# A change to a kernel

A Trainium2 kernel in Tile for eight cores. Each change is traced through the code before it is run; then its result is given, and at the end why.

## The inputs

From the reference program:

~~~python
kernel_name = 'mk_xattn_ffn_d1_seqx_r4_8b2873'
~~~

The reference program's inputs, by name, type and shape, before any split over the cores:

~~~text
x: bfloat16 [32, 128, 256]
ctx_768: bfloat16 [32, 128, 192]
L0_xattn_Wq: bfloat16 [256, 256]
L0_xattn_bq: bfloat16 [256]
L0_xattn_Wk: bfloat16 [192, 256]
L0_xattn_bk: bfloat16 [256]
L0_xattn_Wv: bfloat16 [192, 256]
L0_xattn_bv: bfloat16 [256]
L0_xattn_Wo: bfloat16 [256, 256]
L0_xattn_bo: bfloat16 [256]
L0_ffn_clip_x: bfloat16 [1]
L0_ffn_clip_down: bfloat16 [1]
L0_ffn_w_gate: bfloat16 [704, 256]
L0_ffn_w_up: bfloat16 [704, 256]
L0_ffn_w_down: bfloat16 [256, 704]
~~~

## The kernel

This version passes the check below.

~~~python
import numpy as np
from concourse.libnrt import get_dma_mask_from_physical, logical_to_physical_core_id
import concourse.tile as tile
from concourse import bass, mybir
F32 = mybir.dt.float32
BF16 = mybir.dt.bfloat16
I8 = mybir.dt.int8
AF = mybir.ActivationFunctionType
OP = mybir.AluOpType
AX = mybir.AxisListType
ET = mybir.EngineType
GROUPS = [list(range(8))]
B, T, C, CK, H, D, I = 4, 128, 256, 192, 16, 16, 704
NT = B * T
IR = I // 8
HR = C // 8
ITILES = [(t, 128) for t in range(5)] + [(5, 64)]
MAGIC = 12582912.0
EPS = 1e-5
def input_shard_spec():
    ax = ("core_a", "core_b", "hbm")
    return {
        "x": (ax, None, None),
        "ctx_768": (ax, None, None),
        "L0_ffn_w_gate": (ax, None),
        "L0_ffn_w_up": (ax, None),
        "L0_ffn_w_down": (ax, None),
    }
def kernel(tc, ins, outs):
    nc = tc.nc
    out = outs[0]
    from contextlib import ExitStack
    V, A, P, PE = nc.vector, nc.scalar, nc.gpsimd, nc.tensor
    with ExitStack() as es:
        cst = es.enter_context(tc.sbuf_pool(name="cst", bufs=1))
        sb = es.enter_context(tc.sbuf_pool(name="sb", bufs=1))
        wk = es.enter_context(tc.sbuf_pool(name="wk", bufs=3))
        es.enter_context(tc.manual_schedule(engines={ET.PE, ET.Activation, ET.DVE, ET.Pool, ET.SP}))
        xt = [cst.tile([128, 2, C], BF16, name=f"xt{h}") for h in range(2)]
        ct = [cst.tile([128, 2, CK], BF16, name=f"ct{h}") for h in range(2)]
        wq = cst.tile([128, 2, C], BF16, name="wq")
        bq = cst.tile([1, C], BF16, name="bq")
        wk_ = cst.tile([97, 2, C], BF16, name="wk_")
        wv_ = cst.tile([97, 2, C], BF16, name="wv_")
        wo = cst.tile([128, 2, C], BF16, name="wo")
        bo = cst.tile([128, C], BF16, name="bo")
        clips = cst.tile([1, 2], BF16, name="clips")
        wgu = cst.tile([IR, 2, C], BF16, name="wgu")
        wd = cst.tile([HR, I], BF16, name="wd")
        V.memset(bo[:], 0.0)
        A.dma_start(out=ct[0][:], in_=ins["ctx_768"][0:2].rearrange("b q c -> q b c"))
        nc.sync.dma_start(out=xt[0][:], in_=ins["x"][0:2].rearrange("b q c -> q b c"))
        nc.sync.dma_start(out=xt[1][:], in_=ins["x"][2:4].rearrange("b q c -> q b c"))
        A.dma_start(out=wk_[0:96, :, :], in_=ins["L0_xattn_Wk"].rearrange("(t p) n -> p t n", p=96))
        nc.sync.dma_start(out=wk_[96:97, 1, :], in_=ins["L0_xattn_bk"][None, :])
        nc.sync.dma_start(out=wq[:], in_=ins["L0_xattn_Wq"].rearrange("(t p) n -> p t n", p=128))
        nc.sync.dma_start(out=bq[:], in_=ins["L0_xattn_bq"][None, :])
        nc.sync.dma_start(out=wv_[0:96, :, :], in_=ins["L0_xattn_Wv"].rearrange("(t p) n -> p t n", p=96))
        nc.sync.dma_start(out=wv_[96:97, 1, :], in_=ins["L0_xattn_bv"][None, :])
        nc.sync.dma_start(out=ct[1][:], in_=ins["ctx_768"][2:4].rearrange("b q c -> q b c"))
        nc.sync.dma_start(out=wo[:], in_=ins["L0_xattn_Wo"].rearrange("(t p) n -> p t n", p=128))
        nc.sync.dma_start(out=bo[0:1, :], in_=ins["L0_xattn_bo"][None, :])
        A.preload_act_table_set("natural_log_exp_and_others")
        ident = cst.tile([128, 128], BF16, name="ident")
        identf = cst.tile([128, 128], F32, name="identf")
        mask = cst.tile([128, 2], F32, name="mask")
        warm = cst.tile([128, 512], BF16, name="warm")
        eps_t = cst.tile([128, 1], F32, name="eps_t")
        ones_b = cst.tile([1, 256], BF16, name="ones_b")
        ones_k = cst.tile([128, 128], BF16, name="ones_k")
        cT = sb.tile([97, 2, NT], BF16, name="cT")
        Va = sb.tile([128, B, H, D + 1], BF16, name="Va")
        P.memset(ident[:], 0.0)
        P.affine_select(ident[:], ident[:], [[-1, 128]], OP.not_equal, 1.0, 0, 1)
        V.memset(warm[:], 0.0)
        V.memset(cT[96:97, :, :], 1.0)
        V.memset(eps_t[:], EPS)
        V.memset(ones_b[:], 1.0)
        P.memset(ones_k[:], 1.0)
        V.tensor_reduce(
            mask[:], ident[:].rearrange("p (g a e) -> p a g e", g=4, a=2), AX.XY, OP.add
        )
        P.memset(Va[:, :, :, D : D + 1], 1.0)
        P.dma_start(out=wgu[:, 0, :], in_=ins["L0_ffn_w_gate"][:, :])
        P.dma_start(out=wgu[:, 1, :], in_=ins["L0_ffn_w_up"][:, :])
        P.dma_start(out=wd[:], in_=ins["L0_ffn_w_down"][:, :])
        P.dma_start(out=clips[:, 0:1], in_=ins["L0_ffn_clip_x"][None, :])
        P.dma_start(out=clips[:, 1:2], in_=ins["L0_ffn_clip_down"][None, :])
        P.tensor_copy(identf[:], ident[:])
        xn = sb.tile([128, B, C], BF16, name="xn")
        xnT = sb.tile([128, 2, NT], BF16, name="xnT")
        QT = sb.tile([128, 2, NT], BF16, name="QT")
        Km = sb.tile([128, 2, 2, NT], BF16, name="Km")
        st1 = sb.tile([128, B, 6], F32, name="st1")
        mv1 = sb.tile([128, B, 2], F32, name="mv1")
        rs1 = sb.tile([128, B], F32, name="rs1")
        qb = sb.tile([128, 2], F32, name="qb")
        kraw = sb.tile([128, 2, 2 * T], BF16, name="kraw")
        def rstd_of(rs, mv):
            A.activation(rs, mv, AF.Ln, bias=eps_t[:])
            A.activation(rs, rs, AF.Exp, scale=-0.5)
        x1 = sb.tile([128, B, C], F32, name="x1")
        xn2 = sb.tile([128, B, C], F32, name="xn2")
        amx = sb.tile([128, B + 1], F32, name="amx")
        wdq = sb.tile([HR, I], BF16, name="wdq")
        msg = sb.tile([128, 4, IR], BF16, name="msg")
        msgd = sb.tile([128, 6, HR], BF16, name="msgd")
        ev = sb.tile([128, 4, 8, IR], BF16, name="ev")
        evd = sb.tile([128, 8, 6, HR], BF16, name="evd")
        P.memset(msgd[:], 0.0)
        krow = cst.tile([1, 2, 128], F32, name="krow")
        xq = sb.tile([128, 2, NT], BF16, name="xq")
        xq8 = sb.tile([128, 2, NT], I8, name="xq8")
        xTs = sb.tile([128, 2, 2 * T], F32, name="xTs")
        hT = sb.tile([128, 6, NT], BF16, name="hT")
        amh = sb.tile([128, 2, 6], F32, name="amh")
        V.memset(amh[:], 0.0)
        V.memset(hT[64:128, 5, :], 0.0)
        psA = es.enter_context(tc.psum_pool(name="psA", bufs=1))
        if True:
            def ps(shape, dt, name, tag, bufs):
                return psA.tile(shape, dt, name=name, tag=tag, bufs=bufs)
            misc = lambda shape, dt, name: ps(shape, dt, name, "misc", 1)
            def warm_up(n, w, cols=512):
                for _ in range(n):
                    PE.matmul(w[:, 0:cols], lhsT=warm[:, 0:128], rhs=warm[:, 0:cols], start=True, stop=True)
            def ctx_T(h):
                p = misc([96, 2, 2 * T], BF16, "cps")
                for bb in range(2):
                    for kt in range(2):
                        PE.transpose(p[:, kt, bb * T : (bb + 1) * T], ct[h][:, bb, kt * 96 : (kt + 1) * 96], ident[:])
                A.copy(cT[0:96, :, h * 256 : (h + 1) * 256], p[:])
            def k_mm(h, p, t):
                hs = slice(h * 256, (h + 1) * 256)
                cs = slice(t * 128, (t + 1) * 128)
                PE.matmul(p, lhsT=wk_[0:96, 0, cs], rhs=cT[0:96, 0, hs], start=True, stop=False)
                PE.matmul(p, lhsT=wk_[:, 1, cs], rhs=cT[:, 1, hs], start=False, stop=True)
            def k_evac(h, p, t, par, act):
                o = Km[:, t, par, h * 256 : (h + 1) * 256]
                if act:
                    A.activation(o, p, AF.Copy, scale=mask[:, par : par + 1])
                else:
                    V.tensor_scalar(o, p, mask[:, par : par + 1], None, OP.mult)
            def v_mm(h):
                p = misc([128, 2, C], F32, "vps")
                for bb in range(2):
                    ts = slice((2 * h + bb) * T, (2 * h + bb + 1) * T)
                    PE.matmul(p[:, bb, :], lhsT=cT[0:96, 0, ts], rhs=wv_[0:96, 0, :], start=True, stop=False)
                    PE.matmul(p[:, bb, :], lhsT=cT[:, 1, ts], rhs=wv_[:, 1, :], start=False, stop=True)
                A.copy(Va[:, 2 * h : 2 * h + 2, :, 0:D], p[:].rearrange("p b (h d) -> p b h d", d=D))
            def ln1_stats(h, bb):
                V.bn_stats(st1[:, 2 * h + bb, :], xt[h][:, bb, :])
                V.bn_aggr(mv1[:, 2 * h + bb, :], st1[:, 2 * h + bb, :])
            def ln1_rstd(h):
                rstd_of(rs1[:, 2 * h : 2 * h + 2], mv1[:, 2 * h : 2 * h + 2, 1])
            def x_T(h, p, kt):
                for bb in range(2):
                    PE.transpose(p[:, bb * T : (bb + 1) * T], xn[:, 2 * h + bb, kt * 128 : (kt + 1) * 128], ident[:])
            def q_bias():
                p = ps([128, 2], F32, "qbp", "ST", 3)
                for t in range(2):
                    PE.matmul(p[:, t : t + 1], lhsT=bq[:, t * 128 : (t + 1) * 128], rhs=ones_b[:, 0:1], start=True, stop=True)
                V.tensor_scalar(qb[:], p[:], 0.25, None, OP.mult)
            def q_mm(h, p, t):
                hs = slice(h * 256, (h + 1) * 256)
                cs = slice(t * 128, (t + 1) * 128)
                for kt in range(2):
                    PE.matmul(p, lhsT=wq[:, kt, cs], rhs=xnT[:, kt, hs], start=kt == 0, stop=kt == 1)
            U = {}
            def rows(u):
                b, r = divmod(u, 4)
                return slice(b * T, (b + 1) * T), slice(32 * r, 32 * r + 32)
            def scores(us, ut):
                mms = [[], []]
                for u in us:
                    U[u] = {"S": ps([128, 4, T], F32, "S", "S", 2)}
                for u in ut:
                    U[u]["ST"] = ps([128, 4, T], F32, "ST", "ST", 3)
                for t in range(2):
                    for u in us:
                        ts, rs_ = rows(u)
                        mms[t].append((U[u]["S"][:, 2 * t : 2 * t + 2, :], QT[rs_, t, ts], Km[rs_, t, :, ts], dict(start=True, stop=True)))
                    for j in (2 * t, 2 * t + 1):
                        for u in ut:
                            ts, rs_ = rows(u)
                            mms[t].append((
                                U[u]["ST"][:, j, :], Km[rs_, j // 2, j % 2, ts], QT[rs_, j // 2, ts],
                                dict(start=j == 0, stop=False, skip_group_check=True),
                            ))
                for o, l, r_, kw in mms[0] + mms[1]:
                    PE.matmul(o, lhsT=l, rhs=r_, **kw)
            def S_max(u):
                m = wk.tile([128, 4], BF16, name="m", bufs=4)
                V.tensor_reduce(m[:], U[u]["S"][:], AX.X, OP.max, negate=True)
                U[u]["m"] = m
            def m_mm(u):
                ST, m = U[u]["ST"], U[u]["m"]
                for j in range(4):
                    PE.matmul(
                        ST[:, j, :], lhsT=m[:, j : j + 1].to_broadcast([128, 128]), rhs=ident[:],
                        start=False, stop=True, skip_group_check=True,
                    )
            def exp(u):
                PT = wk.tile([128, 4, T], BF16, name="PT", bufs=4)
                A.activation(PT[:], U[u]["ST"][:], AF.Exp)
                U[u]["PT"] = PT
            O, X = {}, {}
            def PV(u):
                b, r = divmod(u, 4)
                if r == 0:
                    O[b] = ps([128, H, D + 1], F32, "O", "O", 2)
                for j in range(4):
                    h = 8 * (j // 2) + 2 * r + (j % 2)
                    PE.matmul(O[b][:, h, :], lhsT=U[u]["PT"][:, j, :], rhs=Va[:, b, h, :], start=True, stop=True)
            def c1_rec(b):
                rec = wk.tile([128, H, 1], F32, name="rec")
                V.reciprocal(rec[:], O[b][:, :, D : D + 1])
                X.setdefault(b, {})["rec"] = rec
            def c1_mul(b):
                On = wk.tile([128, H, D], BF16, name="On")
                V.tensor_tensor(On[:], O[b][:, :, 0:D], X[b]["rec"][:].to_broadcast([128, H, D]), OP.mult)
                X[b]["On"] = On
            def c2(b):
                p = ps([128, 2, T], BF16, "oT_ps", *(("misc", 1) if b < 2 else ("O", 2)))
                oT = wk.tile([128, 2, T], BF16, name="oT")
                On = X[b]["On"][:].rearrange("p h d -> p (h d)")
                for t in range(2):
                    PE.transpose(p[:, t, :], On[:, t * 128 : (t + 1) * 128], ident[:])
                A.copy(oT[:], p[:])
                X[b]["oT"] = oT
            def c3a(b):
                xp = ps([128, C], F32, "xp", *(("misc", 1) if b < 2 else ("S", 2)))
                PE.matmul(xp[:], lhsT=ident[:], rhs=xt[b // 2][:, b % 2, :], start=True, stop=False)
                PE.matmul(xp[:], lhsT=ones_k[:], rhs=bo[:], start=False, stop=False)
                X.setdefault(b, {})["xp"] = xp
            def c3b(b):
                for t in range(2):
                    PE.matmul(X[b]["xp"][:], lhsT=X[b]["oT"][:, t, :], rhs=wo[:, t, :], start=False, stop=t == 1)
            def c4_stats(b):
                X[b]["st"] = wk.tile([128, 6], F32, name="st2")
                V.bn_stats(X[b]["st"][:], x1[:, b, :] if b == 0 else X[b]["xp"][:])
            def c4_aggr(b):
                X[b]["mv"] = wk.tile([128, 2], F32, name="mv2")
                V.bn_aggr(X[b]["mv"][:], X[b]["st"][:])
            def c4_copy(b):
                A.copy(x1[:, b, :], X[b]["xp"][:])
            def c4_rstd(b):
                rs2 = wk.tile([128, 1], F32, name="rs2")
                rstd_of(rs2[:], X[b]["mv"][:, 1:2])
                X[b]["rs"] = rs2
            def c4_nb(b):
                nb2 = wk.tile([128, 1], F32, name="nb2")
                P.tensor_scalar(nb2[:], X[b]["mv"][:, 0:1], -1.0, X[b]["rs"][:], OP.mult, OP.mult)
                X[b]["nb"] = nb2
            def c4_xn2(b):
                P.tensor_scalar(xn2[:, b, :], x1[:, b, :], X[b]["rs"][:], X[b]["nb"][:], OP.mult, OP.add)
            def c4_max(b):
                V.tensor_reduce(amx[:, b : b + 1], xn2[:, b, :], AX.X, OP.max, apply_absolute_value=True)
            W = {}
            am = wk.tile([IR, 3], F32, name="am_w", bufs=1)
            sc = wk.tile([IR, 3], F32, name="sc_w", bufs=1)
            inv = wk.tile([IR, 3], F32, name="inv_w", bufs=1)
            V.memset(am[:], 1.0)
            def w_absmax_gu():
                V.tensor_reduce(am[:, 0:2], wgu[:], AX.X, OP.max, apply_absolute_value=True)
            def w_absmax_d():
                V.tensor_reduce(am[0:HR, 2:3], wd[:], AX.X, OP.max, apply_absolute_value=True)
            def w_scale(c):
                V.tensor_scalar(sc[:, c], am[:, c], 1.0 / 127.0, None, OP.mult)
            def w_inv(c):
                V.reciprocal(inv[:, c], sc[:, c])
            GU, DN = slice(0, 2), slice(2, 3)
            gq = sb.tile([IR, 2, C], BF16, name="gq")
            def w_quant():
                for g in range(2):
                    tmp = wk.tile([IR, C], F32, name="tmp_gu", bufs=2)
                    P.tensor_scalar(tmp[:], wgu[:, g, :], inv[:, g : g + 1], MAGIC, OP.mult, OP.add)
                    P.tensor_scalar(gq[:, g, :], tmp[:], -MAGIC, sc[:, g : g + 1], OP.add, OP.mult)
            def w_quant_d():
                tmp = wk.tile([HR, I], F32, name="tmp_d", bufs=1)
                P.tensor_scalar(tmp[:], wd[:], inv[0:HR, 2:3], MAGIC, OP.mult, OP.add)
                P.tensor_scalar(wdq[:], tmp[:], -MAGIC, sc[0:HR, 2:3], OP.add, OP.mult)
            def w_T():
                p = misc([128, 4, IR], BF16, "wps")
                for g in range(2):
                    for kt in range(2):
                        PE.transpose(p[:, 2 * g + kt, :], gq[:, g, kt * 128 : (kt + 1) * 128], ident[0:IR, 0:IR])
                A.copy(msg[:], p[:])
            def w_Td():
                p = misc([128, 6, HR], BF16, "wpd")
                for t, n in ITILES:
                    PE.transpose(p[0:n, t, :], wdq[:, t * 128 : t * 128 + n], ident[0:HR, 0:HR])
                A.copy(msgd[:, 0:5, :], p[:, 0:5, :])
                A.copy(msgd[0:64, 5, :], p[0:64, 5, :])
            def w_send():
                with tc.collective(replica_groups=GROUPS, shared_outs=[ev[:], evd[:]], sems=2) as cc:
                    r0, r1 = cc.sems
                    inc = cc.remote_dma_broadcast_einops(ev[:], msg[:], remote_sem=r0, repeat="R p g f -> S p g R f")
                    incd = cc.remote_dma_broadcast_einops(evd[:], msgd[:], remote_sem=r1, repeat="R p t f -> S p R t f")
                    cc.wait_inc(r0, inc, acquire=[ev[:]])
                    cc.wait_inc(r1, incd, acquire=[evd[:]])
            def bn1(b):
                V.bn_stats(st1[:, b, :], xt[b // 2][:, b % 2, :])
            def ag1(b):
                V.bn_aggr(mv1[:, b, :], st1[:, b, :])
            def xn1(b):
                V.tensor_scalar(xn[:, b, :], xt[b // 2][:, b % 2, :], mv1[:, b, 0:1], rs1[:, b : b + 1], OP.subtract, OP.mult)
            wps = ps([128, 512], F32, "warmp", "ST", 3)
            warm_up(6, wps)
            cp = [ps([96, 2 * T], BF16, "cps", "O", 2) for _ in range(2)]
            for kt in range(2):
                for bb in range(2):
                    PE.transpose(cp[kt][:, bb * T : (bb + 1) * T], ct[0][:, bb, kt * 96 : (kt + 1) * 96], ident[:])
            warm_up(1, wps)
            ln1_stats(0, 0)
            ln1_stats(0, 1)
            ln1_rstd(0)
            bn1(2)
            A.copy(cT[0:96, 0, 0:256], cp[0][:])
            V.tensor_copy(cT[0:96, 1, 0:256], cp[1][:])
            xn1(0)
            xn1(1)
            bn1(3)
            kp = [ps([128, 2 * T], F32, "kps", "S", 2) for _ in range(2)]
            k_mm(0, kp[0][:], 0)
            xp_ = [ps([128, 2 * T], BF16, "xps", "O", 2) for _ in range(2)]
            x_T(0, xp_[0], 0)
            x_T(0, xp_[1], 1)
            k_mm(0, kp[1][:], 1)
            k_evac(0, kp[0][:], 0, 0, True)
            V.tensor_copy(xnT[:, 0, 0:256], xp_[0][:])
            q_bias()
            A.copy(xnT[:, 1, 0:256], xp_[1][:])
            k_evac(0, kp[0][:], 0, 1, True)
            k_evac(0, kp[1][:], 1, 0, False)
            ag1(2)
            ag1(3)
            k_evac(0, kp[1][:], 1, 1, False)
            qp = [ps([128, 2 * T], F32, "qps", "O", 2), ps([128, 2 * T], F32, "qps2", "O", 2)]
            for t in range(2):
                q_mm(0, qp[t][:], t)
            A.activation(QT[:, 0, 0:256], qp[0][:], AF.Identity, bias=qb[:, 0:1], scale=0.25)
            V.tensor_scalar(QT[:, 1, 0:256], qp[1][:], 0.25, qb[:, 1:2], OP.mult, OP.add)
            ln1_rstd(1)
            xn1(2)
            xn1(3)
            v_mm(0)
            kinv = cst.tile([1, 2], F32, name="kinv")
            def k0():
                A.activation(kinv[:], clips[:], AF.Exp, scale=-1.0)
            def k1():
                V.tensor_scalar(kinv[:], kinv[:], 127.0, 127.0, OP.mult, OP.add)
            def k2():
                V.reciprocal(kinv[:], kinv[:])
            def k3():
                V.tensor_copy(krow[:], kinv[:].unsqueeze(2).to_broadcast([1, 2, 128]))
            def run(tab, u):
                for f, *args in tab.get(u, []):
                    f(*args)
            def k_half1():
                p = ps([128, 2, 2 * T], F32, "kps1", "O", 2)
                for t in range(2):
                    k_mm(1, p[:, t, :], t)
                A.copy(kraw[:], p[:])
            def k_mask(b):
                for par in range(2):
                    ts, hs = slice(b * T, (b + 1) * T), slice((b - 2) * T, (b - 1) * T)
                    P.tensor_scalar(Km[:, :, par, ts], kraw[:, :, hs], mask[:, par : par + 1], None, OP.mult)
            def x_half1():
                p = ps([128, 2, 2 * T], BF16, "xps1", "O", 2)
                for kt in range(2):
                    x_T(1, p[:, kt, :], kt)
                A.copy(xnT[:, :, 256:512], p[:])
            def q_half1():
                p = misc([128, 2, 2 * T], F32, "qps1")
                for t in range(2):
                    q_mm(1, p[:, t, :], t)
                for t in range(2):
                    A.activation(QT[:, t, 256:512], p[:, t, :], AF.Identity, bias=qb[:, t : t + 1], scale=0.25)
            EARLY = {0: [(ctx_T, 1), (x_half1,)]}
            MID = {1: [(w_inv, DN), (w_quant_d,), (k_mask, 2)], 2: [(w_scale, GU)]}
            LATE = {
                0: [(q_half1,), (k_half1,), (w_absmax_d,), (w_scale, DN)],
                1: [(v_mm, 1), (w_absmax_gu,)],
                2: [(w_inv, GU), (w_quant,), (k_mask, 3), (w_Td,), (k0,)],
                3: [(c1_rec, 0), (c1_mul, 0), (w_T,), (w_send,)],
                4: [(k1,), (c2, 0)],
                5: [(c1_rec, 1), (k2,), (c1_mul, 1), (c3a, 0), (c3b, 0), (c4_copy, 0)],
                6: [(k3,), (c2, 1)],
                7: [(c1_rec, 2), (c4_stats, 0), (c1_mul, 2), (c4_aggr, 0), (c3a, 1), (c3b, 1), (c4_rstd, 0), (c4_nb, 0), (c4_xn2, 0)],
            }
            scores((0, 1), (0, 1))
            for p in range(8):
                a_, b_ = 2 * p, 2 * p + 1
                S_max(a_)
                run(MID, p)
                S_max(b_)
                run(EARLY, p)
                scores((a_ + 2, b_ + 2) if p < 7 else (), (a_, b_) if p else ())
                m_mm(a_)
                exp(a_)
                m_mm(b_)
                exp(b_)
                if p:
                    PV(a_ - 2)
                    PV(a_ - 1)
                run(LATE, p)
            xT = [ps([128, 2, 2 * T], F32, "xT", "ST", 3) for _ in range(2)]
            def xn2_T(b):
                for t in range(2):
                    PE.transpose(xT[b // 2][:, t, (b % 2) * T : (b % 2 + 1) * T], xn2[:, b, t * 128 : (t + 1) * 128], identf[:])
            def c4_xn2_act(b):
                A.activation(xn2[:, b, :], X[b]["xp"][:], AF.Identity, bias=X[b]["nb"][:], scale=X[b]["rs"][:])
            wps = ps([128, 512], F32, "warmp", "ST", 3)
            PV(14)
            c3a(2)
            c2(2)
            PV(15)
            c1_rec(3)
            c4_stats(1)
            c3a(3)
            c4_copy(1)
            c3b(2)
            c1_mul(3)
            c4_aggr(1)
            c2(3)
            c4_rstd(1)
            xn2_T(0)
            c4_stats(2)
            warm_up(1, wps)
            c4_max(0)
            c4_aggr(2)
            c3b(3)
            c4_nb(1)
            c4_xn2(1)
            c4_rstd(2)
            warm_up(3, wps)
            c4_nb(2)
            c4_stats(3)
            c4_xn2_act(2)
            xn2_T(1)
            mm = wk.tile([128, 2], F32, name="mm", bufs=1)
            c4_aggr(3)
            c4_rstd(3)
            c4_nb(3)
            V.tensor_reduce(mm[:, 0:1], X[3]["xp"][:], AX.X, OP.max)
            c4_max(1)
            V.tensor_reduce(mm[:, 1:2], X[3]["xp"][:], AX.X, OP.min)
            c4_max(2)
            V.tensor_scalar(amx[:, 3:5], mm[:], X[3]["mv"][:, 0:1], X[3]["rs"][:], OP.subtract, OP.mult)
            xn2_T(2)
            c4_copy(2)
            warm_up(5, wps)
        def max_send(am, nm, behind):
            mine = cst.tile([1, 1], F32, name="mine" + nm)
            every = cst.tile([1, 8], F32, name="every" + nm)
            a1 = cst.tile([128, 1], F32, name="a1" + nm)
            V.tensor_reduce(a1[:], am, AX.X, OP.max, apply_absolute_value=True)
            behind()
            p1 = ps([1, 128], F32, "p1", "O", 2)
            PE.transpose(p1[:], a1[:], identf[:])
            V.tensor_reduce(mine[:], p1[:], AX.X, OP.max)
            with tc.collective(replica_groups=GROUPS, shared_outs=[every[:]], sems=1) as cc:
                (recv,) = cc.sems
                inc = cc.remote_dma_broadcast_einops(every[:], mine[:], remote_sem=recv, repeat="R p f -> S p (R f)")
                cc.wait_inc(recv, inc, acquire=[every[:]])
            return every
        def max_scale(every, k, nm):
            p2 = ps([128, 8], F32, "p2", "O", 2)
            PE.matmul(p2[:], lhsT=k, rhs=every[:], start=True, stop=True)
            s = cst.tile([128, 1], F32, name="s" + nm)
            inv = cst.tile([128, 1], F32, name="inv" + nm)
            V.tensor_reduce(s[:], p2[:], AX.X, OP.max)
            V.reciprocal(inv[:], s[:])
            return s, inv
        def behind_x():
            c4_xn2_act(3)
            A.copy(xTs[:], xT[0][:])
            c4_copy(3)
            A.preload_act_table(AF.Silu)
        everyx = max_send(amx[:], "x", behind_x)
        xn2_T(3)
        warm_up(1, wps)
        sx, invx = max_scale(everyx, krow[:, 0, :], "x")
        warm_up(4, wps)
        V.tensor_scalar(xq8[:, :, 0:256], xTs[:], invx[:], None, OP.mult)
        V.tensor_copy(xq[:, :, 0:256], xq8[:, :, 0:256])
        A.activation(xq8[:, :, 256:512], xT[1][:], AF.Copy, scale=invx[:])
        A.copy(xq[:, :, 256:512], xq8[:, :, 256:512])
        hmin = wk.tile([128, NT], BF16, name="hmin", bufs=1)
        if True:
            def h_min(t, n):
                V.tensor_scalar(hmin[0:n, :], hT[0:n, t, :], 1.0, None, OP.mult, OP.min, accum_out=amh[0:n, 1, t : t + 1])
            for t, n in ITILES:
                G = ps([128, NT], F32, "G", *(("S", 2) if t < 3 else ("ST", 3) if t < 5 else ("S", 2)))
                Up = ps([128, NT], F32, "Up", *(("O", 2) if t % 3 < 2 else ("misc", 1)))
                isl = slice(t * 128, t * 128 + n)
                for g, Pt in ((0, G), (1, Up)):
                    for hs in (slice(0, 256), slice(256, 512)) if t == 0 else (slice(0, 512),):
                        for kt in range(2):
                            PE.matmul(
                                Pt[0:n, hs], lhsT=ev[:, 2 * g + kt, :, :].rearrange("p r f -> p (r f)")[:, isl],
                                rhs=xq[:, kt, hs], start=kt == 0, stop=kt == 1,
                            )
                sg = wk.tile([128, NT], F32, name="sg")
                A.activation(sg[0:n, :], G[0:n, :], AF.Silu, scale=sx[0:n, :])
                V.tensor_tensor_reduce(
                    hT[0:n, t, :], Up[0:n, :], sg[0:n, :], sx[0:n, :], -3.0e38, OP.mult, OP.max, accum_out=amh[0:n, 0, t : t + 1]
                )
                if t:
                    h_min(t - 1, 128)
            h_min(5, 64)
        ot = sb.tile([128, B, C], BF16, name="ot")
        every = sb.tile([128, 8, B, C], BF16, name="every")
        hq8 = sb.tile([128, 6, NT], I8, name="hq8")
        hq = sb.tile([128, 6, NT], BF16, name="hq")
        if True:
            wps = ps([128, 512], F32, "warmp", "S", 2)
            warm_up(7, wps)
            everyh = max_send(amh[:].rearrange("p a t -> p (a t)"), "h", lambda: None)
            warm_up(3, wps)
            sh, invh = max_scale(everyh, krow[:, 1, :], "h")
            warm_up(6, wps)
            yps = []
            for b in range(B):
                ts = slice(b * T, (b + 1) * T)
                V.tensor_scalar(hq8[:, :, ts], hT[:, :, ts], invh[:], None, OP.mult)
                A.copy(hq[:, 0:4, ts], hq8[:, 0:4, ts])
                P.tensor_copy(hq[:, 4:6, ts], hq8[:, 4:6, ts])
                yp = ps([128, C], F32, "yp", *(("O", 2) if b < 2 else ("misc", 1) if b == 2 else ("ST", 3)))
                for t, n in ITILES:
                    PE.matmul(yp[:], lhsT=hq[0:n, t, ts], rhs=evd[0:n, :, t, :], start=t == 0, stop=t == 5)
                yps.append(yp)
            for b in range(B):
                V.scalar_tensor_tensor(ot[:, b, :], yps[b][:], sh[:], x1[:, b, :], OP.mult, OP.add)
            out_b = out.rearrange("(r b) q c -> b q r c", b=B)
            with tc.collective(replica_groups=GROUPS, shared_outs=[every[:]], sems=B) as cc:
                for arm in tc.SwitchCoreId([ET.Pool, ET.SP, ET.Activation], n=128):
                    r = arm.logical % 8
                    phys = [logical_to_physical_core_id(arm.logical - r + k, arm.node_id_4) for k in range(8)]
                    masks = [get_dma_mask_from_physical(p, phys[0]) for p in phys]
                    if r == 0:
                        cc.wait_entry_barrier(synchronizes=[])
                    for b in range(B):
                        if r:
                            cc.remote_dma(
                                every[:, r, b, :], ot[:, b, :], remote_sem=cc.sems[b],
                                pid=phys[0] % 8, routing_id=arm.pa.rid, dma_engine_mask=masks[r],
                            )
                        else:
                            inc = sum(bin(m).count("1") for m in masks[1:])
                            cc.wait_inc(cc.sems[b], inc, acquire=[every[:, :, b, :]])
                            A.dma_start(out=out[b], in_=ot[:, b, :])
                            nc.sync.dma_start(out=out_b[b][:, 1:8, :], in_=every[:, 1:8, b, :])
~~~

## The check

Each version is built for the chip and then run in the instruction-level simulator with its race detector on. The run must end, and the outputs must be finite and agree with the reference within bounds. A version can fail by a data race, a semaphore race, a deadlock, NaN or inf, wrong values, a read of memory that it has not written, or a refusal by the build. The simulator fills memory that was never written with NaN and refuses most reads of bytes that still belong to an earlier tile. Tile gives a tile its slot at its first write; tiles of one tag take their slots in the order in which the code first writes them, while other ready work may be reordered; a deadlock over slots is found when the kernel is built.

## Change 1, to the kernel above

~~~diff
--- before.py
+++ after.py
@@ -17,6 +17,7 @@
 ITILES = [(t, 128) for t in range(5)] + [(5, 64)]
 MAGIC = 12582912.0
 EPS = 1e-5
+CLAMP = 10000.0
 def input_shard_spec():
     ax = ("core_a", "core_b", "hbm")
     return {
@@ -167,6 +168,7 @@
                 for kt in range(2):
                     PE.matmul(p, lhsT=wq[:, kt, cs], rhs=xnT[:, kt, hs], start=kt == 0, stop=kt == 1)
             U = {}
+            mall = sb.tile([128, 16, 4], BF16, name="mall")
             def rows(u):
                 b, r = divmod(u, 4)
                 return slice(b * T, (b + 1) * T), slice(32 * r, 32 * r + 32)
@@ -190,8 +192,8 @@
                 for o, l, r_, kw in mms[0] + mms[1]:
                     PE.matmul(o, lhsT=l, rhs=r_, **kw)
             def S_max(u):
-                m = wk.tile([128, 4], BF16, name="m", bufs=4)
-                V.tensor_reduce(m[:], U[u]["S"][:], AX.X, OP.max, negate=True)
+                m = mall[:, u, :]
+                V.tensor_reduce(m, U[u]["S"][:], AX.X, OP.max, negate=True)
                 U[u]["m"] = m
             def m_mm(u):
                 ST, m = U[u]["ST"], U[u]["m"]
@@ -377,6 +379,69 @@
                     q_mm(1, p[:, t, :], t)
                 for t in range(2):
                     A.activation(QT[:, t, 256:512], p[:, t, :], AF.Identity, bias=qb[:, t : t + 1], scale=0.25)
+            flag = cst.tile([1, 1], F32, name="flag")
+            def clip_flag():
+                a = cst.tile([128, 1], F32, name="mabs")
+                V.tensor_reduce(a[:], mall[:].rearrange("p u j -> p (u j)"), AX.X, OP.max, apply_absolute_value=True)
+                p = misc([1, 128], F32, "mabs_T")
+                PE.transpose(p[:], a[:], identf[:])
+                V.tensor_reduce(flag[:], p[:], AX.X, OP.max)
+            def clip_attention():
+                bits = nc.values_load(
+                    flag[:].bitcast(mybir.dt.int32), engines=[ET.PE, ET.Activation, ET.DVE, ET.Pool, ET.SP],
+                    skip_runtime_bounds_check_because="any value is fine, it is only compared",
+                )
+                with tc.If(bits > int(np.float32(CLAMP - 144.0).view(np.int32))):
+                    for b in range(B):
+                        Ob = ps([128, H, D + 1], F32, "Oc", "O", 2)
+                        for r in range(4):
+                            ts, rs_ = rows(4 * b + r)
+                            S = misc([128, 4, T], F32, "Sc")
+                            for t in range(2):
+                                PE.matmul(S[:, 2 * t : 2 * t + 2, :], lhsT=QT[rs_, t, ts], rhs=Km[rs_, t, :, ts], start=True, stop=True)
+                            Sc = wk.tile([128, 4, T], F32, name="Sc_s", bufs=1)
+                            V.tensor_scalar(Sc[:], S[:], CLAMP, -CLAMP, OP.min, OP.max)
+                            m = wk.tile([128, 4], F32, name="m_c", bufs=1)
+                            V.tensor_reduce(m[:], Sc[:], AX.X, OP.max, negate=True)
+                            Pc = wk.tile([128, 4, T], BF16, name="Pc", bufs=1)
+                            for j in range(4):
+                                A.activation(Pc[:, j, :], Sc[:, j, :], AF.Exp, bias=m[:, j : j + 1])
+                            pT = misc([128, 4, T], BF16, "pT")
+                            for j in range(4):
+                                PE.transpose(pT[:, j, :], Pc[:, j, :], ident[:])
+                            PT = wk.tile([128, 4, T], BF16, name="PTc", bufs=1)
+                            A.copy(PT[:], pT[:])
+                            for j in range(4):
+                                h = 8 * (j // 2) + 2 * r + (j % 2)
+                                PE.matmul(Ob[:, h, :], lhsT=PT[:, j, :], rhs=Va[:, b, h, :], start=True, stop=True)
+                        rec = wk.tile([128, H, 1], F32, name="rec_c", bufs=1)
+                        V.reciprocal(rec[:], Ob[:, :, D : D + 1])
+                        On = wk.tile([128, H, D], BF16, name="On_c", bufs=1)
+                        V.tensor_tensor(On[:], Ob[:, :, 0:D], rec[:].to_broadcast([128, H, D]), OP.mult)
+                        p = misc([128, 2, T], BF16, "oTc")
+                        for t in range(2):
+                            PE.transpose(p[:, t, :], On[:].rearrange("p h d -> p (h d)")[:, t * 128 : (t + 1) * 128], ident[:])
+                        oT = wk.tile([128, 2, T], BF16, name="oT_c", bufs=1)
+                        A.copy(oT[:], p[:])
+                        xp = X[3]["xp"] if b == 3 else misc([128, C], F32, "xpc")
+                        PE.matmul(xp[:], lhsT=ident[:], rhs=xt[b // 2][:, b % 2, :], start=True, stop=False)
+                        PE.matmul(xp[:], lhsT=ones_k[:], rhs=bo[:], start=False, stop=False)
+                        for t in range(2):
+                            PE.matmul(xp[:], lhsT=oT[:, t, :], rhs=wo[:, t, :], start=False, stop=t == 1)
+                        st = wk.tile([128, 6], F32, name="st_c", bufs=1)
+                        V.bn_stats(st[:], xp[:])
+                        mv = wk.tile([128, 2], F32, name="mv_c", bufs=1)
+                        V.bn_aggr(mv[:], st[:])
+                        rs = X[3]["rs"] if b == 3 else wk.tile([128, 1], F32, name="rs_c", bufs=1)
+                        rstd_of(rs[:], mv[:, 1:2])
+                        V.tensor_scalar(xn2[:, b, :], xp[:], mv[:, 0:1], rs[:], OP.subtract, OP.mult)
+                        V.tensor_reduce(amx[:, b : b + 1], xn2[:, b, :], AX.X, OP.max, apply_absolute_value=True)
+                        if b < 3:
+                            A.copy(x1[:, b, :], xp[:])
+                            xn2_T(b)
+                        else:
+                            V.tensor_copy(amx[:, 4:5], amx[:, 3:4])
+                            V.tensor_scalar(X[3]["nb"][:], mv[:, 0:1], -1.0, rs[:], OP.mult, OP.mult)
             EARLY = {0: [(ctx_T, 1), (x_half1,)]}
             MID = {1: [(w_inv, DN), (w_quant_d,), (k_mask, 2)], 2: [(w_scale, GU)]}
             LATE = {
@@ -416,6 +481,7 @@
             c3a(2)
             c2(2)
             PV(15)
+            clip_flag()
             c1_rec(3)
             c4_stats(1)
             c3a(3)
@@ -450,7 +516,8 @@
             V.tensor_scalar(amx[:, 3:5], mm[:], X[3]["mv"][:, 0:1], X[3]["rs"][:], OP.subtract, OP.mult)
             xn2_T(2)
             c4_copy(2)
-            warm_up(5, wps)
+            warm_up(1, wps)
+            clip_attention()
         def max_send(am, nm, behind):
             mine = cst.tile([1, 1], F32, name="mine" + nm)
             every = cst.tile([1, 8], F32, name="every" + nm)
@@ -480,7 +547,7 @@
             A.preload_act_table(AF.Silu)
         everyx = max_send(amx[:], "x", behind_x)
         xn2_T(3)
-        warm_up(1, wps)
+        warm_up(4, wps)
         sx, invx = max_scale(everyx, krow[:, 0, :], "x")
         warm_up(4, wps)
         V.tensor_scalar(xq8[:, :, 0:256], xTs[:], invx[:], None, OP.mult)
~~~

### Trace

1. The diff, hunk by hunk.
 - A constant `CLAMP = 10000.0`.
 - A new SBUF tile `mall` [128, 16, 4] BF16 (128 bytes a partition) in `sb`.
 - `S_max` writes `mall[:, u, :]` instead of a rotating `wk` tile `m` of four slots.
 - New `flag` [1, 1] F32. `clip_flag` has a Vector reduce of `mall` into `mabs`, a PE transpose into a `misc` PSUM tile, and a Vector reduce into `flag`.
 - New `clip_attention` loads `flag` into registers on five engines and opens a `tc.If`. Its body uses tags `O` and `misc`, new `wk` tiles with `bufs=1`, and `xn2`, `amx`, `x1`, `xT`, `X[3]`.
 - A call `clip_flag()` between `PV(15)` and `c1_rec(3)`.
 - `warm_up(5, wps)` becomes `warm_up(1, wps)` plus `clip_attention()`.
 - A later `warm_up(1, wps)` becomes `warm_up(4, wps)`.

2. `mall` coverage. The loop is `for p in range(8)` with `a_, b_ = 2 * p, 2 * p + 1`. Trip 0 writes u = 0 and 1, trip 3 writes 6 and 7, trip 7 writes 14 and 15. All 64 elements per partition are therefore written before `clip_flag` reads `mall[:].rearrange("p u j -> p (u j)")`. Each u writes its own 8 bytes, so no slot is reused. `m_mm` takes `m[:, j : j + 1]` of a view of shape [128, 4], the same shape as before. No unwritten byte is read here.

3. Operands of `clip_flag`. `a` is [128, 1] F32 in SBUF, and `PE.transpose(p[:], a[:], identf[:])` gives [1, 128] F32 in PSUM, the shape `max_send` already uses. `identf` comes from `P.tensor_copy(identf[:], ident[:])` early on. The Vector reduce has one PSUM input and an SBUF output. The Trainium skill lets VectorE read PSUM, so the operands are legal.

4. PSUM budget. The tags are `S` 2, `ST` 3, `O` 2 and `misc` 1, eight banks in all, which the skill's PSUM page gives as the whole memory. No tag grows. However, `misc` has exactly one slot, so `mabs_T` can be written only after the previous `misc` tile has been released.

5. Question: which tile holds `misc` when `clip_flag` runs? The users near the end of the loop are:
 - LATE 4, `c2(0)`: `oT_ps` with `("misc", 1) if b < 2`, read by `A.copy(oT[:], p[:])`.
 - LATE 5, `c3a(0)`: `xp` in `misc`, whose last reader is `c4_copy(0)` in the same trip.
 - LATE 6, `c2(1)`: `oT_ps` again, copied out at once.
 - LATE 7, `c3a(1)`: `xp` with `("misc", 1) if b < 2`, filled by `c3b(1)`.
 After the loop come `PV(14)`; `c3a(2)`, where b = 2 selects `S`; `c2(2)`, where b = 2 selects `O`; and `PV(15)`. None of these uses `misc`. The holder is `X[1]["xp"]`.

6. Question: have the readers of `X[1]["xp"]` been issued by then? `c4_stats(b)` reads `x1[:, b, :] if b == 0 else X[b]["xp"][:]`, so for b = 1 it reads the PSUM tile on VectorE. `c4_copy(1)` runs `A.copy(x1[:, b, :], X[b]["xp"][:])` on ScalarE. The new order is `PV(15)`, `clip_flag()`, `c1_rec(3)`, `c4_stats(1)`, `c3a(3)`, `c4_copy(1)`. Both readers stand after `clip_flag()`. The tile is still live.

7. Per-queue order around the call:
 - VectorE: reduce `mall` into `a`; reduce `p` into `flag`; `c1_rec(3)` reciprocal; `c4_stats(1)` bn_stats on `X[1]["xp"]`.
 - PE: `PV(15)` matmuls; transpose into `mabs_T`; `c3a(3)`; `c3b(2)`.
 - ScalarE: `c2(2)` copy; `c4_copy(1)`.
 The `flag` reduce needs the transpose. The transpose needs the `misc` slot. The slot needs `c4_stats(1)` and `c4_copy(1)`. `c4_stats(1)` sits on VectorE behind the `flag` reduce. That is a cycle with two VectorE instructions in it.

8. Question: can the scheduler lift `c4_stats(1)` above the `flag` reduce and break the cycle? The kernel enters `tc.manual_schedule(engines={ET.PE, ET.Activation, ET.DVE, ET.Pool, ET.SP})`, which names DVE and PE among the engines whose order is the author's. The internals of that call are not printed. The body is hand interleaved throughout, and one line shows that order binds: `c4_stats` reads `x1` for b = 0 only. `c4_stats(0)` stands in LATE 7 while `c2(1)` needs `misc` in LATE 6, so a PSUM read there would have met this same trap. The code avoids it for b = 0, and nothing avoids it for b = 1. The skill also calls the VectorE queue strict FIFO, so the hardware would not reorder it either.

9. Question: could `mabs_T` and `xp` occupy different slots? Both name tag `misc` with count 1 (`misc = lambda ...: ps(shape, dt, name, "misc", 1)`). They share one slot.

10. Remaining places, the `If` body. `Oc` in `O` comes after the readers of `O[3]` (`c1_mul(3)`) and of `oT_ps` (`c2(3)`), all written earlier than `clip_attention()`. `misc` tiles inside follow one another: `Sc` is read by the clamp before `pT`, and `pT` is copied before the next `Sc`. For b = 3 it reuses `X[3]["xp"]`, whose earlier readers (`c4_stats(3)` and the two reduces) precede it, while `behind_x` reads it afterwards. `xn2_T(b)` for b < 3 writes `xT` banks before `A.copy(xTs[:], xT[0][:])`. No second cycle appears on these lines.

11. Remaining places, numbers. The threshold is the bit pattern of 9856.0, a positive float, and `flag` is a maximum of absolute values, so the integer comparison orders them properly. With layer-normalised queries the branch should not be taken. The added SBUF per partition is about 2 KiB for `Sc_s`, 1 KiB each for `Pc` and `PTc`, and roughly 1 KiB for the rest, which is small.

12. Weighing. The `misc` cycle is met on the printed order of every run, branch taken or not, because `clip_flag()` is outside the `If`. It involves no data values and would precede any numeric fault. The only uncertainty is whether `manual_schedule` keeps VectorE in written order, and the `b == 0` special case supports that it does. The forecast is a deadlock over the single `misc` slot, most likely found while the kernel is built.

Verdict before the run: it deadlocks (chance of passing: 7 in 100).

### Result

The version deadlocked.

~~~text
concourse.bass_interp.DeadlockException: Deadlock detected!
Tile mabs_T_703 (needed by I-704, InstMatmult from kernel.py::387) is waiting for a slot of tag 'misc' of pool 'psA' (bufs=1); all of that tag's slots are held by xp_671.
If the tiles on a line above must be live at the same time, raise bufs= for their tag or give some of them another tag.
Core 0, ins I-705, InstTensorReduce from kernel.py::388 deadlocked waiting for instruction I-704, InstMatmult from kernel.py::387 to complete in instruction I-705
Core 0, ins I-707, InstReciprocal from kernel.py::219 deadlocked waiting for instruction I-705, InstTensorReduce from kernel.py::388 to start in instruction I-707
Core 0, ins I-709, InstBNStats from kernel.py::243 deadlocked waiting for instruction I-707, InstReciprocal from kernel.py::219 to start in instruction I-709
Core 0, ins I-711, InstMatmult from kernel.py::235 deadlocked waiting for instruction I-704, InstMatmult from kernel.py::387 to start in instruction I-711
Core 0, ins I-712, InstMatmult from kernel.py::236 deadlocked waiting for instruction I-711, InstMatmult from kernel.py::235 to start in instruction I-712
Core 0, ins I-713, InstTensorCopy from kernel.py::248 deadlocked waiting for instruction I-709, InstBNStats from kernel.py::243 to complete in instruction I-713
Core 0, ins I-714, InstMatmult from kernel.py::240 deadlocked waiting for instruction I-712, InstMatmult from kernel.py::236 to start in instruction I-714
Core 0, ins I-715, InstMatmult from kernel.py::240 deadlocked waiting for instruction I-714, InstMatmult from kernel.py::240 to start in instruction I-715
Core 0, ins I-717, InstTensorTensor from kernel.py::223 deadlocked waiting for instruction I-707, InstReciprocal from kernel.py::219 to complete in instruction I-717
Core 0, ins I-717, InstTensorTensor from kernel.py::223 deadlocked waiting for instruction I-709, InstBNStats from /opt
~~~

## Trying a fix

Steps 5 to 8 found this fault: `mabs_T_703` is the `misc` tile of `clip_flag`, and `xp_671` is `X[1]["xp"]`. The waiting I-705 holds I-707 and I-709, and I-713 waits for I-709. The transpose must follow both readers, `c4_stats(1)` and `c4_copy(1)`.

~~~diff
--- before.py
+++ after.py
@@ -482,9 +482,9 @@
             c2(2)
             PV(15)
-            clip_flag()
             c1_rec(3)
             c4_stats(1)
             c3a(3)
             c4_copy(1)
+            clip_flag()
             c3b(2)
             c1_mul(3)
~~~

Both readers of `X[1]["xp"]` now stand before `clip_flag()` and need nothing from the transpose, so `misc` falls free. No other `misc` tile comes before the `If`, and the PSUM total stays at eight banks. The remaining risk is the first build of the `tc.If` body and the register load, which the deadlock may have hidden; their slot orders show no cycle, so a pass is likely. Chance of passing: 84 in 100.

The patched version passed the check.

The run confirms that the order cycle is gone and that the `If` body builds; which branch ran is not printed, and the patched version was not run on a chip. The patch cures the fault for the check and keeps all of the change. `c3b(2)` now stands behind the transpose on PE, and `c1_mul(3)` behind both reduces of `clip_flag` on VectorE. The text before the patch is too strict in "The transpose must follow both readers". Only `c4_stats(1)` had to be written before the `flag` reduce. `c4_copy(1)` is on ScalarE, where `clip_flag` has no instruction, and it was held only through `c4_stats(1)`. The check showed no other fault.

## Why change 1 failed

The rule is from the message and the code: the first write of a new tile on a one-slot tag waits for every reader of the holder, so no such reader may itself wait, through data or through an engine's kept order, for work that needs the new tile. Here `c4_stats(1)` stood behind the `flag` reduce on VectorE. Before the change no `misc` tile was written between `c3a(1)` and the `Up` tile of t = 2, so the late readers of `X[1]["xp"]` held up nothing.

On a chip. The build stops while the instructions are being ordered, so no program exists and nothing reaches a chip.

The trace in hindsight. The forecast was right. Steps 5 to 7 decided it: holder, unissued readers, and the Vector and PE queues.

Step 8 is false in "`c4_stats(0)` stands in LATE 7 while `c2(1)` needs `misc` in LATE 6, so a PSUM read there would have met this same trap". Between the two points VectorE has only `S_max(14)`, `S_max(15)` and `c1_rec(2)`, and what these read from PE (`scores` of trip 6, `PV(10)` and `PV(11)` among it) is written before `c2(1)`. So `c2(1)` would only have waited for such a read, without a cycle, and the `b == 0` case is no evidence that order binds. Step 12 leans on the same false point in "the `b == 0` special case supports that it does". The waits "to start" in the message settle that doubt: order on DVE and PE was kept.

The `If` body of step 10 is not settled by the failed build. The patched version keeps it unchanged and passes; which branch ran is not printed.

To carry over. When a new PSUM tile is put on a tag with one slot in a hand-ordered kernel, find the tile that holds the slot and list its readers and its writes. For each reader or write of it that stands after the new tile's first write, follow what it waits for, by data and by the order of its engine. A path back to work that needs the new tile is a deadlock.
